# A change to a kernel

A Trainium2 kernel in raw Bass. Each change is traced through the code before it is run; then its result is given, and at the end why.

## The inputs

The reference program's inputs, by name, type and shape:

~~~text
L0_attn_x: float32 [16, 256, 128]
L0_attn_W_in: float32 [128, 256]
L0_attn_conv_x_w: float32 [4, 1, 128]
L0_attn_conv_x_b: float32 [128]
L0_attn_conv_z_w: float32 [4, 1, 128]
L0_attn_conv_z_b: float32 [128]
L0_attn_W_xdbl: float32 [128, 96]
L0_attn_W_dt: float32 [64, 128]
L0_attn_inv_dt: float32 [128]
L0_attn_D: float32 [128]
L0_attn_W_out: float32 [256, 128]
L0_attn_b_out: float32 [128]
L0_ffn_Wqkv: float32 [6, 128, 3072]
L0_ffn_q_scale: float32 [6, 64]
L0_ffn_k_scale: float32 [6, 64]
L0_ffn_Wo: float32 [6, 1024, 128]
L0_ffn_ln_g: float32 [6, 128]
L0_ffn_ln_b: float32 [6, 128]
L0_ffn_W1: float32 [6, 128, 682]
L0_ffn_b1: float32 [6, 682]
L0_ffn_W2: float32 [6, 341, 128]
L0_ffn_b2: float32 [6, 128]
~~~

## The kernel

This version passes the check below. Parts that the changes do not touch are left out, as marked.

~~~python
from contextlib import ExitStack
import numpy as np
import concourse.bass as bass
from concourse import mybir
ALU = mybir.AluOpType
ACT = mybir.ActivationFunctionType
AX_X = mybir.AxisListType.X
F32 = mybir.dt.float32
F32R = mybir.dt.float32r
P = 128
BATCH, SEQ, DIM = 16, 256, 128
TOKENS = BATCH * SEQ
GB = 2
GT = GB * SEQ
GROUPS = TOKENS // GT
TILES = TOKENS // P
DEPTH, HEADS, DH, WINDOW = 6, 16, 64, 32
INNER = HEADS * DH
PAIRS = HEADS // 2
FF = int(DIM * 4 * 2 / 3)
FCH = [(0, 128), (128, 128), (256, FF - 256)]
D_STATE, DT_RANK, D_CONV = 16, 64, 4
QK_SCALE = 8.0
MASKED = -1e30
R_LOG2 = 24
NBLK = 2 * PAIRS
STEPS = PAIRS * GB
UW = 2 * P + WINDOW
# ... lines 29 to 34 stand in the diff
NSQ = 8
KUP = float(2 ** (R_LOG2 // 2))
ITEMS = DEPTH * GROUPS
CHUNKS = 8
WC = 512
W1C = FF
ROLES = ("prev2", "prev", "cur", "next")
# ... lines 42 to 67 left out
BANK_USES = [use for step in BANK_STEPS for use in step]
BANK_OF = {use[1:3]: use[3] for use in BANK_USES}
def build(nc, x_in, W_in, W_xdbl, W_dt, W_out, mvec, Wqkv, Wo, W1, W2, lvec, tabs_c, mask_c, ident_c,
          headsum_c, statepick_c, out):
    ctx = ExitStack()
    with ctx:
        def sb(name, shape, dt=F32):
            return ctx.enter_context(nc.sbuf_tensor(name, shape, dt))
        def sem(name):
            return ctx.enter_context(nc.semaphore(name))
        xT = sb("xT", [P, TOKENS])
        rot = sb("rot", [P, 2 * PAIRS, GT])
        wide = sb("wide", [P, PAIRS, GT])
        sq = sb("sq", [P, NSQ, GT])
# ... lines 82 to 96 left out
        pr = sb("pr", [P, 4, 2, UW])
        pt = sb("pt", [P, 4, 2, 2, P + WINDOW])
        rkb = sb("rkb", [P, KSLOT, GT])
        rkb_r = rkb[:, :, :].bitcast(F32R)
        xn_h = sb("xn_h", [P, GT], F32R)
        xn_l = sb("xn_l", [P, GT], F32R)
        gg = sb("gg", [P, 3, GT])
# ... lines 104 to 107 left out
        ident = sb("ident", [P, P])
# ... lines 109 to 121 left out
        mv = sb("mv", [P, NMV])
        st = rsum[:, 0:4 * TILES].rearrange("p (a t) -> p a t", t=TILES)
        eps = sb("eps", [P, 1])
        bank = [ctx.enter_context(nc.psum_tensor(f"bank{i}", [P, GT], F32)) for i in range(8)]
        k_dram = nc.dram_tensor("k_scratch", (2, 2, 4, GT), F32, kind="Internal").ap()
        s_dram = nc.dram_tensor("s_scratch", (P, TOKENS), F32, kind="Internal").ap()
        rotw = rot[:, :, :].rearrange("p a n -> p (a n)")
        wide_f = wide[:, :, :].rearrange("p a n -> p (a n)")
        vt_f = vtok[:, :, :].rearrange("p a n -> p (a n)")
        mx = bank[1][:, UW:UW + 4].rearrange("p (t i) -> p t i", t=2)
        xtok = rotw[:, 0:TOKENS].rearrange("p (t c) -> p t c", c=DIM)
# ... lines 133 to 139 stand in the diff
        w_out = ab[:, 1, 1, 0:2 * P]
        PADW = SEQ + D_CONV - 1
# ... lines 142 to 154 stand in the diff
        ln0_mean = sem("ln0_mean")
        ln0_sq = sem("ln0_sq")
        ln0_var = sem("ln0_var")
        ln0_rstd = sem("ln0_rstd")
        ln0_xn = sem("ln0_xn")
        ln0_tr = sem("ln0_tr")
        ln0_xT = sem("ln0_xT")
        consts_made = sem("consts_made")
# ... lines 163 to 171 stand in the diff
        w_hi, w_lo = sem("w_hi"), sem("w_lo")
        lv_ok, lvq_ok = sem("lv_ok"), sem("lvq_ok")
        x_hi, x_split = sem("x_hi"), sem("x_split")
        swap_in = [sem(f"swap_in_{r}") for r in range(2)]
        qk_proj, qk_sq, qk_mul, qk_rot = sem("qk_proj"), sem("qk_sq"), sem("qk_mul"), sem("qk_rot")
        sq_part, sq_clamp, r_ln, r_exp = (sem(n) for n in ("sq_part", "sq_clamp", "r_ln", "r_exp"))
        k_kept = sem("k_kept")
        kb_in = [sem(f"kb_in_{r}") for r in range(KSLOT)]
        v_proj, v_sb = sem("v_proj"), sem("v_sb")
        rq_T, rq_sb = sem("rq_T"), sem("rq_sb")
        k_norm = sem("k_norm")
        sc_ps, sc_max, sc_bias, p_exp, p_rden, p_norm, p_T, p_Tsb, o_ps, o_sb = (
            sem(n) for n in ("sc_ps", "sc_max", "sc_bias", "p_exp", "p_rden", "p_norm", "p_T", "p_Tsb", "o_ps", "o_sb"))
        at_out, at_add = sem("at_out"), sem("at_add")
        xs_in = sem("xs_in")
        f_cen, f_xc, f_sq, f_var, f_ln, f_rstd, f_xn, f_gb, f_hi, f_split = (
            sem(f"f_{n}") for n in ("cen", "xc", "sq", "var", "ln", "rstd", "xn", "gb", "hi", "split"))
        f_g, f_gcp, f_gelu, f_a, f_h, f_dn, f_add = (sem(f"f_{n}") for n in ("g", "gcp", "gelu", "a", "h", "dn", "add"))
# ... lines 190 to 196 stand in the diff
                    g_mul, g_T, g_out]
        block = ctx.enter_context(nc.Block())
        def held(eng, n):
            if not isinstance(n, int):
                eng.to_reg(n)
            return n
        class Bases:
            def __init__(self, eng, it, credited, plain=()):
                if isinstance(it, int):
                    self.n = {m: it * m + CREDIT for m in credited}
                    self.z = {m: it * m for m in plain}
                else:
                    self.n = {m: eng.snap(it * m + CREDIT) for m in credited}
                    self.z = {m: eng.snap(it * m) for m in plain}
        def use_bank(kind, i):
            return bank[BANK_OF[kind, i]]
        def group_of(role, o):
            return o[ROLES.index(role)]
        def flow(eng, turn, credited, plain=()):
            def bases(it):
                return Bases(eng, it, credited, plain)
            def layer(l):
                with eng.Fori(0, 2) as h:
                    for k in range(2):
                        g = eng.snap(h * 2 + k)
                        it = eng.snap(h * 2 + (l * GROUPS + (2 + k)))
                        turn(bases(it), (-2, -1, 0, 1), k, (g, eng.snap(g + 1), eng.snap(g + 4)),
# ... lines 224 to 227 left out
            with eng.Fori(0, DEPTH - 1) as l:
                layer(l)
                for k, kind in enumerate(("load", "T0", "T1", "T2")):
                    turn(bases(eng.snap(l * GROUPS + (6 + k))), (-2, -1, 0, 1), k % 2,
                         ((4 + k) % GROUPS, (5 + k) % GROUPS, k % GROUPS), kind, l)
# ... lines 233 to 236 left out
            turn(bases(ITEMS), (-2, -1, None, None), 0, (6, 7, None), "", l)
            turn(bases(ITEMS + 1), (-2, None, None, None), 1, (7, None, None), "", l)
        def head_scale(t, p, b):
            m = p % 4 // 2
            return t[:, p // 4, 2 * b:2 * b + 2, p % 2, 2 * m:2 * m + 2]
        def three_pass(eng, o, wh, wl, ah, al):
# ... lines 243 to 248 stand in the diff
            return ap.rearrange("p (b t) -> p b t", b=GB)
        def qk_chunk(t, a):
            return t[:, :, :].rearrange("p (r a) c -> p r (a c)", r=2)[:, :, 2 * P * a:2 * P * a + 2 * P]
        def chunk_views(c):
            if c in (0, 2, 3, 4):
                a = max(c - 1, 0)
                return (raw[:, c % 2, :].rearrange("p (r n) -> p r n", r=2), qk_chunk(wqk_h, a), qk_chunk(wqk_l, a))
            if c in (1, 5):
                cols = slice(WC * (c // 5), WC * (c // 5) + WC)
                return raw[:, c % 2, :], wv_h[:, cols], wv_l[:, cols]
            cols = slice(FF * (c - 6), FF * (c - 6) + FF)
            return raw[:, c % 2, 0:FF], w1_h[:, cols], w1_l[:, cols]
        @block.sync
        def _(sp_e):
            sp_e.dma_start(xtok, x_in.rearrange("b (t p) c -> p (b t) c", p=P)).then_inc(xtok_in, 16)
            for dst, src in ((ident[:, :], ident_c), (w_in, W_in), (mv[:, :], mvec),
                             (w_xdbl, W_xdbl), (w_dt[0:DT_RANK, :], W_dt),
                             (w_out[:, :].rearrange("p (t c) -> p t c", t=2), W_out.rearrange("(t p) c -> p t c", p=P)),
                             (statepick[0:96, :, :], statepick_c), (lv_all[:, :], lvec),
# ... lines 268 to 276 stand in the diff
                    sp_e.wait_ge(w_lo, done)
                if c in (0, 2, 3, 4):
                    a = max(c - 1, 0)
                    for r in range(2):
                        cols = slice(INNER * r + 2 * P * a, INNER * r + 2 * P * a + 2 * P)
                        sp_e.dma_start(raw[:, c % 2, 2 * P * r:2 * P * r + 2 * P],
                                       Wqkv[bass.ds(layer, 1), :, cols].rearrange("l p n -> p (l n)"))\
                            .then_inc(raw_in[c % 2], 16)
                elif c in (1, 5):
                    c0 = 2 * INNER + WC * (c // 5)
                    sp_e.dma_start(raw[:, c % 2, :], Wqkv[bass.ds(layer, 1), :, c0:c0 + WC].rearrange("l p n -> p (l n)"))\
                        .then_inc(raw_in[c % 2], 16)
                else:
                    c0 = FF * (c - 6)
                    sp_e.dma_start(raw[:, c % 2, 0:FF], W1[bass.ds(layer, 1), :, c0:c0 + FF].rearrange("l p n -> p (l n)"))\
                        .then_inc(raw_in[c % 2], 16)
            def load_wo(layer):
                sp_e.dma_start(wo[:, :, :], Wo[bass.ds(layer, 1), :, :].rearrange("l (t p) c -> p (l t) c", p=P))\
# ... lines 295 to 300 left out
            def turn(n, o, par, gs, kind, l):
# ... lines 302 to 304 left out
                def swap(j, q):
                    made = held(sp_e, n16 + (16 * q + j + 1))
                    sp_e.wait_ge(qk_mul, made)
# ... lines 308 to 328 left out
                def shift(q):
# ... lines 330 to 332 left out
                    sp_e.dma_start(seqs(xs)[0:64], src[0:64]).then_inc(xs_in, 16)
                    sp_e.dma_start(seqs(xs)[64:128, :, 1:SEQ], src[64:128, :, 0:SEQ - 1]).then_inc(xs_in, 16)
# ... lines 335 to 360 left out
            sp_e.wait_ge(f_add, ITEMS + CREDIT)
# ... lines 362 to 364 left out
            with sp_e.Fori(0, GROUPS) as g:
                sp_e.wait_ge(g_out, g + 1 + CREDIT)
                sp_e.dma_start(ov[:, bass.ds(g * 4, 4), :], xtok[:, bass.ds(g * 4, 4), :]).then_inc(out_dma, 16)
            sp_e.wait_ge(out_dma, 16 * GROUPS)
        @block.tensor
        def _(pe):
            pe.wait_ge(consts_in, 16 * NCONST)
            pe.wait_ge(ln0_xn, 1)
            for t in range(TILES):
                if t >= 16 and t % 4 == 0:
                    pe.wait_ge(ln0_xT, t // 4 - 3)
                mm = pe.transpose(bank[t // 4 % 4][:, t % 4 * P:t % 4 * P + P], xtok[:, t, :], ident[:, :])
# ... lines 377 to 407 stand in the diff
                chunk0 = pe.snap((l + 1) * CHUNKS) if kind in ("T0", "T1", "T2") else None
                def free_bank(k):
                    reader = {"qk": (qk_sq, n16, 16), "rqT": (rq_sb, n2, 2), "wo": (at_add, n1, 1), "cen": (f_xc, n1, 1),
                              "var": (f_ln, n1, 1), "g": (f_gcp, n3, 3), "a": (f_h, n3, 3), "dn": (f_add, n1, 1)}
                    before = dict(zip(ROLES, (-3 if prev2 is not None else None, prev2, prev, cur)))
                    for b in range(k - 1, k - 1 - len(BANK_USES), -1):
                        role, what, i, bk = BANK_USES[b]
                        q = group_of(role, o) if b >= 0 else before[role]
                        if bk == BANK_USES[k][3] and q is not None:
                            read, base, per = reader[what]
                            pe.wait_ge(read, base + (q * per + i + 1))
                            return
                def q_norms(h, q, bk):
# ... lines 421 to 423 left out
                    for t in range(4):
                        mm = pe.transpose(bk[:, t * P:t * P + P], rsum[:, t * P:t * P + P], ident[:, :])
                    mm.then_inc(rq_T, 1)
                def project(j, q, bk):
                    if j == 0:
                        pe.wait_ge(x_split, n1 + (q + 1))
# ... lines 430 to 432 left out
                    three_pass(pe, bk[:, :], wqk_h[:, blk, :], wqk_l[:, blk, :],
                               xh[:, 1 - par, :, :].rearrange("p b t -> p (b t)"),
                               xl[:, 1 - par, :, :].rearrange("p b t -> p (b t)")).then_inc(qk_proj, 1)
# ... lines 436 to 452 left out
                def square_sums(k, q):
                    pe.wait_ge(qk_sq, n16 + (16 * q + 4 * k + 4))
                    if k % 2 == 0:
                        pe.wait_ge(sq_clamp, n2 + (2 * q + k // 2))
# ... lines 457 to 460 left out
                    mm.then_inc(sq_part, 1)
                def scores(s):
# ... lines 463 to 470 left out
                    for half, c, k0 in SCORE_TILES:
                        part = slice(64 * (half % 2), 64 * (half % 2) + 64)
# ... lines 473 to 502 left out
                def project_out(c, q):
                    if c == 0 and kind in ("start", "T2"):
                        pe.wait_ge(wo_in, 16 if kind == "start" else pe.snap(l * 16 + 32))
# ... lines 506 to 516 left out
                def up(half, c, q, bk):
# ... lines 518 to 523 left out
                    three_pass(pe, bk[0:cn, :], w1_h[:, cols], w1_l[:, cols], xn_h[:, :], xn_l[:, :]).then_inc((f_a, f_g)[half], 1)
                def down(c, q):
                    cn = FCH[c][1]
                    if c == 0 and kind == "first":
                        pe.wait_ge(w2_in, l * 32 + 32 if isinstance(l, int) else pe.snap(l * 32 + 32))
# ... lines 529 to 575 left out
            with pe.Fori(0, GROUPS) as g:
                pe.wait_ge(g_mul, g + 1 + CREDIT)
                pe.wait_ge(g_out, g + CREDIT)
                for t in range(4):
                    mm = pe.transpose(bank[0][:, t * P:t * P + P], ab[:, 1, 0, t * P:t * P + P], ident[:, :])
                mm.then_inc(g_T, 1)
        @block.scalar
        def _(act):
            act.wait_ge(ln0_mean, 1)
            act.activation(xsq, xtok, ACT.Square).then_inc(ln0_sq, 1)
            act.wait_ge(ln0_var, 1)
            act.activation(st[:, 2, :], st[:, 1, :], ACT.Ln).then_inc(link["act"], 1)
            act.wait_ge(link["act"], 1)
# ... lines 589 to 618 stand in the diff
                landed = held(act, total * layer + due if isinstance(layer, int) else act.snap(layer * total + due))
                settle(act)
                act.wait_ge(raw_in[c % 2], landed)
                src, hi, _ = chunk_views(c)
                act.activation(hi, src, ACT.Copy).then_inc(w_hi, 1)
            def turn(n, o, par, gs, kind, l):
                prev2, prev, cur, nxt = o
                n1, n2, n3, n4, n8, n16 = (n.n[k] for k in (1, 2, 3, 4, 8, 16))
                nl = act.snap(l + 1) if kind in ("T0", "T2") else None
                def square(j, q):
                    act.wait_ge(qk_mul, n16 + (16 * q + j + 1))
                    if j % 4 == 0 and (cur is not None or j >= 8):
                        act.wait_ge(sq_part, n4 + (4 * q + j // 4 - 1))
                    act.activation(sq[:, j % NSQ, :], use_bank("qk", j)[:, :], ACT.Square).then_inc(qk_sq, 1)
                def probabilities(s):
# ... lines 634 to 638 left out
                    for i in range(2):
                        for t in range(2):
                            cs = slice(0, P) if t == 0 else slice(P, UW)
                            ins = act.activation(pr[:, s % 4, i, cs], sm[:, s % 2, i, cs], ACT.Exp,
                                                 bias=nb[:, s, t, i:i + 1], scale=head_scale(rq, p, b)[:, t, i:i + 1],
                                                 accum_out=den[:, s, t, i:i + 1])
                    ins.then_inc(p_exp, 1)
                def copy_outputs(p, q):
# ... lines 647 to 649 left out
                    act.activation(wide[:, p, :], bank[3][:, :], ACT.Copy).then_inc(o_sb, 1)
                def copy_v(i, q):
                    c, b = i // 2, i % 2
                    act.wait_ge(v_proj, n8 + (8 * q + i + 1))
                    act.activation(vtok[:, 2 * b:2 * b + 2, c * VW:c * VW + VW],
                                   bank[3][:, :].rearrange("p (t c) -> p t c", t=2), ACT.Copy).then_inc(v_sb, 1)
                def norms(h, q, ln):
                    if q is not None:
                        act.wait_ge(sq_clamp, n2 + (2 * q + h + 1))
                        act.activation(rsum[:, :], rsum[:, :], ACT.Ln, scale=float(2 ** R_LOG2)).then_inc(r_ln, 1)
                    if ln is not None:
                        act.wait_ge(f_var, n1 + (ln + 1))
                        act.activation(xs, use_bank("var", 0)[:, :], ACT.Ln, bias=eps[:, 0:1]).then_inc(f_ln, 1)
                    if q is not None:
                        act.wait_ge(r_ln, n2 + (2 * q + h + 1))
                        act.activation(rsum[:, :], rsum[:, :], ACT.Exp, scale=-0.5).then_inc(r_exp, 1)
                    if ln is not None:
                        act.wait_ge(f_ln, n1 + (ln + 1))
                        act.activation(xs, xs, ACT.Exp, scale=-0.5).then_inc(f_rstd, 1)
                def gate(c, q):
                    cn = FCH[c][1]
                    act.wait_ge(f_g, n3 + (3 * q + c + 1))
                    act.activation(gg[0:cn, c, :], use_bank("g", c)[0:cn, :], ACT.Identity,
                                   bias=lv[0:cn, V_B1G + c:V_B1G + c + 1]).then_inc(f_gcp, 1)
                def gelu(q):
                    for c in range(3):
                        cn = FCH[c][1]
                        act.wait_ge(f_gcp, n3 + (3 * q + c + 1))
                        act.activation(gg[0:cn, c, :], gg[0:cn, c, :], ACT.Gelu).then_inc(f_gelu, 1)
# ... lines 679 to 684 left out
                for s in range(16):
# ... lines 686 to 695 left out
                    if s == 7 and prev is not None:
                        act.wait_ge(f_cen, n1 + (prev + 1))
                        act.activation(xs, use_bank("cen", 0)[:, :], ACT.Square).then_inc(f_sq, 1)
                        act.activation(xn, use_bank("cen", 0)[:, :], ACT.Copy).then_inc(f_xc, 1)
# ... lines 700 to 710 left out
                        split_high(nl, 7)
                    if nxt is not None:
                        square(s, nxt)
                    if s == 10 and prev is not None:
                        act.wait_ge(f_gb, n1 + (prev + 1))
                        act.activation(xn_h[:, :], xn, ACT.Copy).then_inc(f_hi, 1)
# ... lines 717 to 723 stand in the diff
                act.wait_ge(f_add, DEPTH * GROUPS + CREDIT)
                act.wait_ge(g_mul, g + CREDIT)
                act.activation(ab[:, 0, 0, :], xT[:, bass.ds(g * GT, GT)], ACT.Silu).then_inc(g_silu, 1)
        @block.gpsimd
# ... lines 728 to 739 stand in the diff
                z128, z256 = n.z[128], n.z[256]
                def normalise(e, q):
                    count = held(pool, n16 + (16 * q + e + 1))
                    settle(pool)
                    pool.wait_ge(p_rden, count)
                    for i in range(2):
                        for t in range(2):
                            cs = slice(0, P) if t == 0 else slice(P, UW)
                            ins = pool.tensor_scalar(pr[:, e % 4, i, cs], pr[:, e % 4, i, cs],
                                                     rden[:, e, t, i:i + 1], 1.0, ALU.mult, ALU.mult)
                    ins.then_inc(p_norm, 1)
                def rotate(j, q):
                    pool.wait_ge(swap_in[j % 2], z256 + (256 * q + 32 * (j // 2) + 32))
                    pool.wait_ge(qk_mul, n16 + (16 * q + j + 1))
                    pool.tensor_tensor(rot[:, PAIRS * (j % 2) + j // 2, :], ab[:, j % 2, 0, :], swp[:, j % 2, :],
                                       ALU.add).then_inc(qk_rot, 1)
                def scale_k(p, q):
                    pool.wait_ge(kb_in[p % KSLOT], z128 + (128 * q + 32 * (p // KSLOT) + 32))
                    pool.wait_ge(qk_rot, n16 + (16 * q + 2 * p + 2))
                    pool.tensor_tensor(rot[:, PAIRS + p, :], rot[:, PAIRS + p, :], rkb[:, p % KSLOT, :], ALU.mult)\
                        .then_inc(k_norm, 1)
                def normed(q):
# ... lines 762 to 768 left out
                    pool.tensor_tensor(xn, xn, xs, ALU.mult).then_inc(f_xn, 1)
# ... lines 770 to 773 left out
                def low(q):
                    pool.wait_ge(f_hi, n1 + (q + 1))
                    pool.tensor_tensor(xn_l[:, :], xn, xn_h[:, :].bitcast(F32), ALU.subtract).then_inc(f_split, 1)
# ... lines 777 to 796 left out
        def _(dve):
            chain = [0]
            def linked(ins):
                chain[0] += 1
                ins.then_inc(link["dve"], 1)
# ... lines 802 to 805 left out
            for pad in (pad_x, pad_z):
                dve.memset(pad[:, :, 0:1], 0.0)
                dve.memset(pad[:, :, 1 + SEQ:PADW], 0.0)
            dve.wait_ge(xtok_in, 16)
            linked(dve.tensor_reduce(st[:, 0, :], xtok, AX_X, ALU.add))
            linked(dve.tensor_scalar(st[:, 1, :], st[:, 0, :], 1.0 / DIM, None, ALU.mult))
            dve.tensor_tensor(xtok, xtok, st[:, 1, :].unsqueeze(2).to_broadcast([P, TILES, DIM]), ALU.subtract)\
                .then_inc(ln0_mean, 1)
            dve.wait_ge(ln0_sq, 1)
            linked(dve.tensor_reduce(st[:, 0, :], xsq, AX_X, ALU.add))
            dve.tensor_scalar(st[:, 1, :], st[:, 0, :], 1.0 / DIM, 1e-5, ALU.mult, ALU.add).then_inc(ln0_var, 1)
            dve.wait_ge(ln0_rstd, 1)
            dve.tensor_tensor(xtok, xtok, st[:, 3, :].unsqueeze(2).to_broadcast([P, TILES, DIM]), ALU.mult)\
                .then_inc(ln0_xn, 1)
            for q in range(GROUPS):
                dve.wait_ge(ln0_tr, q + 1)
                dve.tensor_copy(xT[:, q * GT:q * GT + GT], bank[q % 4][:, :]).then_inc(ln0_xT, 1)
            dve.wait_ge(consts_in, 16 * NCONST)
            dve.tensor_scalar(center_w[:, :], ident[:, :], 1.0 / DIM, None, ALU.subtract)
            dve.tensor_copy(pick_B[0:96, :, :], statepick[0:96, 0:D_STATE, :])
            dve.tensor_copy(pick_C[0:96, :, :], statepick[0:96, D_STATE:2 * D_STATE, :])
# ... lines 827 to 885 stand in the diff
                dve.wait_ge(w_hi, made)
                src, hi, lo = chunk_views(c)
                dve.tensor_tensor(lo, src, hi.bitcast(F32), ALU.subtract).then_inc(w_lo, 1)
            def layer_tables(layer):
                base = layer * 2 if isinstance(layer, int) else dve.snap(layer * 2)
                dve.tensor_copy(lvq[:, :], lv_all[:, bass.ds(layer * NVEC + V_QS, 2)]).then_inc(lvq_ok, 1)
                dve.wait_ge(lvq_ok, base + 1)
                for i, (c, up) in enumerate(((0, 1.0), (0, 1.0), (1, KUP), (1, KUP))):
                    ins = dve.tensor_scalar(ltab[:, i, :], tab[:, i, :], lvq[:, c:c + 1], up, ALU.mult, ALU.mult)
                ins.then_inc(lvq_ok, 1)
                dve.wait_ge(lvq_ok, base + 2)
            def layer_vectors(layer):
                dve.tensor_copy(lv[:, :], lv_all[:, bass.ds(layer * NVEC, NVEC)]).then_inc(lv_ok, 1)
                dve.wait_ge(lv_ok, layer + 1)
            def split_high_x(g, buf):
                src = seqs(xT[:, bass.ds(g * GT, GT)])
                dve.tensor_copy(xh[0:64, buf, :, :], src[0:64])
                dve.tensor_copy(xh[64:128, buf, :, 1:SEQ], src[64:128, :, 0:SEQ - 1]).then_inc(x_hi, 1)
            def split_low_x(g, buf, count, half):
                src = seqs(xT[:, bass.ds(g * GT, GT)])
                if half == 0:
                    dve.wait_ge(x_hi, count)
                    dve.tensor_tensor(xl[0:64, buf, :, :], src[0:64], xh[0:64, buf, :, :].bitcast(F32), ALU.subtract)
                else:
                    dve.tensor_tensor(xl[64:128, buf, :, 1:SEQ], src[64:128, :, 0:SEQ - 1],
                                      xh[64:128, buf, :, 1:SEQ].bitcast(F32), ALU.subtract).then_inc(x_split, 1)
            def turn(n, o, par, gs, kind, l):
# ... lines 913 to 916 left out
                def products(j, q):
                    dve.wait_ge(qk_proj, n16 + (16 * q + j + 1))
                    if cur is not None or j >= 2:
                        dve.wait_ge(qk_rot, n16 + (16 * q + j - 1))
                    for i in range(2):
                        ins = dve.tensor_tensor(seqs(ab[:, j % 2, i, :]), seqs(use_bank("qk", j)[:, :]),
                                                ltab[:, 2 * (j % 2) + i:2 * (j % 2) + i + 1, :]
                                                .to_broadcast([P, GB, SEQ]), ALU.mult)
                    ins.then_inc(qk_mul, 1)
                def scale_q(h, q):
# ... lines 927 to 930 left out
                    dve.tensor_scalar(nrq[:, h, :, :, :], src, -up, None, ALU.mult).then_inc(rq_sb, 1)
                def residual(q):
                    dve.wait_ge(at_out, n4 + (4 * q + 4))
                    dst = xT[:, bass.ds(gs[1] * GT, GT)]
                    dve.tensor_tensor(dst, dst, use_bank("wo", 0)[:, :], ALU.add).then_inc(at_add, 1)
# ... lines 936 to 943 left out
                def copy_probs(e, q):
# ... lines 945 to 948 left out
                    dve.tensor_copy(pt[:, e % 4, :, :, 0:P],
                                    bank[2][:, :].rearrange("p (i t c) -> p i t c", i=2, t=2)).then_inc(p_Tsb, 1)
                def maxima(s):
# ... lines 952 to 957 left out
                    for i in range(2):
                        for t in range(2):
                            cs = slice(0, P) if t == 0 else slice(P, UW)
                            ins = dve.tensor_tensor_reduce(sm[:, s % 2, i, cs], bank[i][:, cs], mask[:, cs],
                                                           1.0, -3e38, ALU.add, ALU.max, mx[:, t, i:i + 1])
                    ins.then_inc(sc_max, 1)
# ... lines 964 to 966 left out
                    dve.tensor_tensor(nb[:, s, :, :], mx, head_scale(nrq, p, b), ALU.mult).then_inc(sc_bias, 1)
                def clamp(h, q):
                    dve.wait_ge(sq_part, n4 + (4 * q + 2 * h + 2))
# ... lines 970 to 972 left out
                    dve.tensor_scalar(rsum[:, :], bank[7][:, :], 1e-24, None, ALU.max).then_inc(sq_clamp, 1)
                def gated(c, q):
# ... lines 975 to 977 left out
                    dve.scalar_tensor_tensor(gg[0:cn, c, :], use_bank("a", c)[0:cn, :], lv[0:cn, V_B1A + c:V_B1A + c + 1],
                                             gg[0:cn, c, :], ALU.add, ALU.mult).then_inc(f_h, 1)
# ... lines 980 to 1043 left out
            with dve.Fori(0, GROUPS) as g:
                dve.wait_ge(g_silu, g + 1)
                dve.wait_ge(g_T, g + CREDIT)
                dve.tensor_tensor(ab[:, 1, 0, :], ab[:, 0, 0, :], rotw[:, bass.ds(TOKENS + g * GT, GT)], ALU.mult)\
                    .then_inc(g_mul, 1)
                dve.wait_ge(g_T, g + 1 + CREDIT)
                dst = rotw[:, bass.ds(g * GT, GT)]
                dve.tensor_tensor(dst, dst, bank[0][:, :], ALU.add).then_inc(g_out, 1)
def constants():
# ... lines 1053 to 1058 left out
    scale = (base[None, :] ** power[:, None]).astype(np.float32)
# ... lines 1060 to 1068 left out
    wide = np.arange(P + WINDOW)[None, :] - WINDOW
# ... lines 1070 to 1114 left out
~~~

## The check

Each version is built for the chip and then run in the instruction-level simulator with its race detector on. The run must end, and the outputs must be finite and agree with the reference within bounds. A version can fail by a data race, a semaphore race, a deadlock, NaN or inf, wrong values, a read of memory that it has not written, or a refusal by the build. The simulator fills memory that was never written with NaN and refuses most reads of bytes that still belong to an earlier tile.

## Change 1, to the kernel above

~~~diff
--- before.py
+++ after.py
@@ -29,6 +29,7 @@
 V_QS, V_KS, V_G, V_B, V_B2, V_B1A, V_B1G, NVEC = 0, 1, 2, 3, 4, 5, 8, 11
 M_CXW, M_CZW, M_CXB, M_CZB, M_DT2, M_D, M_BO, NMV = 0, 4, 8, 9, 10, 11, 12, 13
 CREDIT = 1
+NH = 3
 VW = INNER // 4
 QUADS = PAIRS // 2
 KSLOT = 2
@@ -133,7 +134,8 @@
         xsq = rotw[:, TOKENS:2 * TOKENS].rearrange("p (t c) -> p t c", c=DIM)
         statepick = vt_f[:, 0:32 * P].rearrange("p (n c) -> p n c", c=P)
         pick_B, pick_C = wqk_h, wqk_l
-        xd_h, xd_l = rkb_r[0:96, 0, :], rkb_r[0:96, 1, :]
+        xd_h = (rkb_r[0:96, 0, :], xn_h[0:96, :])
+        xd_l = (rkb_r[0:96, 1, :], xn_l[0:96, :])
         w_in = ab[:, 0, 0, 0:2 * P]
         w_xdbl = ab[:, 0, 1, 0:DT_RANK + 2 * D_STATE]
         w_dt = ab[:, 1, 0, 0:P]
@@ -142,13 +144,16 @@
         pad_x = sm[:, 0, :, 0:PADW]
         pad_z = sm[:, 1, :, 0:PADW]
         ct = [rot[:, i, :] for i in range(4)]
-        u, z_act, xd, delta, du, acc, yy, dtmp = (rot[:, 4 + i, :] for i in range(8))
-        dA = [rot[:, 12 + i, :] for i in range(2)]
-        dBu = [rot[:, 14 + i, :] for i in range(2)]
-        hst = [wide[:, i, :] for i in range(2)]
-        hC = [wide[:, 2 + i, :] for i in range(2)]
-        sp = [wide[:, 4 + i, :] for i in range(2)]
-        s_out = wide[:, 6, :]
+        u, z_act, delta, du = ([rot[:, i, :], rot[:, i + 1, :]] for i in (4, 6, 9, 11))
+        xd, yy = rot[:, 8, :], rot[:, 13, :]
+        sp = [rot[:, 14 + i, :] for i in range(2)]
+        hst = [wide[:, i, :] for i in range(NH)]
+        hC = [wide[:, NH + i, :] for i in range(4)]
+        s_out = wide[:, 7, :]
+        dA = [sq[:, i, :] for i in range(3)]
+        dBu = [sq[:, 3 + i, :] for i in range(3)]
+        B_sb = [sq[:, 6 + i, :] for i in range(2)]
+        C_sb = [gg[:, i, :] for i in range(2)]
         consts_in = sem("consts_in")
         xtok_in = sem("xtok_in")
         link = {e: sem(f"{e}_link") for e in ("dve", "act")}
@@ -163,9 +168,9 @@
         m_proj, m_pad, m_conv, m_silu, m_xdbl, m_xd = (sem(f"m_{n}") for n in ("proj", "pad", "conv", "silu", "xdbl", "xd"))
         m_dt, m_soft, m_soft2, m_softl, m_delta, m_B, m_C = (
             sem(f"m_{n}") for n in ("dt", "soft", "soft2", "softl", "delta", "B", "C"))
-        m_dA, m_dBu, m_scan, m_hC, m_acc, m_y, m_s, m_sout, m_sdma = (
-            sem(f"m_{n}") for n in ("dA", "dBu", "scan", "hC", "acc", "y", "s", "sout", "sdma"))
-        m_x, m_cv, m_rl, m_du = (sem(f"m_{n}") for n in ("x", "cv", "rl", "du"))
+        m_Bs, m_Cs, m_dA, m_dBu, m_scan, m_hC, m_acc, m_y, m_s, m_sout, m_sdma = (
+            sem(f"m_{n}") for n in ("Bs", "Cs", "dA", "dBu", "scan", "hC", "acc", "y", "s", "sout", "sdma"))
+        m_cv, m_rl, m_du = (sem(f"m_{n}") for n in ("cv", "rl", "du"))
         m_xh, m_xsplit = sem("m_xh"), sem("m_xsplit")
         raw_in = [sem(f"raw_in_{r}") for r in range(2)]
         wo_in, w2_in = sem("wo_in"), sem("w2_in")
@@ -190,7 +195,7 @@
         s_in = sem("s_in")
         g_silu, g_mul, g_T, g_out, out_dma = (sem(n) for n in ("g_silu", "g_mul", "g_T", "g_out", "out_dma"))
         NCONST = 11
-        credited = [m_sout, m_conv, m_s, m_sdma, x_hi, x_split, qk_proj, qk_sq, qk_mul, qk_rot, sq_part, sq_clamp,
+        credited = [x_hi, x_split, qk_proj, qk_sq, qk_mul, qk_rot, sq_part, sq_clamp,
                     r_ln, r_exp, v_proj, v_sb, rq_T, rq_sb, k_norm, sc_ps, sc_max, sc_bias,
                     p_exp, p_rden, p_norm, p_T, p_Tsb, o_ps, o_sb, at_out, at_add, f_cen, f_xc, f_sq, f_var,
                     f_ln, f_rstd, f_xn, f_gb, f_hi, f_split, f_g, f_gcp, f_gelu, f_a, f_h, f_dn, f_add,
@@ -243,6 +248,17 @@
             eng.matmul(o, wh, ah, start=True, stop=False)
             eng.matmul(o, wl, ah, start=False, stop=False)
             return eng.matmul(o, wh, al, start=False, stop=True)
+        def after(eng, what, g, per, k):
+            if not isinstance(g, int):
+                eng.wait_ge(what, eng.snap(g * per + k))
+            elif g * per + k > 0:
+                eng.wait_ge(what, g * per + k)
+        def state_groups(eng, group):
+            group(0, 0, True)
+            with eng.Fori(0, (GROUPS - 2) // 2) as h:
+                group(eng.snap(h * 2 + 1), 1, True)
+                group(eng.snap(h * 2 + 2), 0, True)
+            group(GROUPS - 1, 1, False)
         def settle(eng):
             eng.wait_ge(consts_made, 1)
         def seqs(ap):
@@ -268,9 +284,9 @@
                              (tab[:, :, :], tabs_c), (mask[:, :], mask_c), (headsum[:, :, :], headsum_c)):
                 sp_e.dma_start(dst, src).then_inc(consts_in, 16)
             with sp_e.Fori(0, GROUPS) as g:
-                sp_e.wait_ge(m_sout, g + 1 + CREDIT)
+                sp_e.wait_ge(m_sout, g + 1)
                 sp_e.dma_start(s_dram[:, bass.ds(g * GT, GT)], s_out).then_inc(m_sdma, 16)
-            sp_e.wait_ge(m_sdma, 16 * GROUPS + CREDIT)
+            sp_e.wait_ge(m_sdma, 16 * GROUPS)
             def load_chunk(layer, c):
                 done = sp_e.snap(layer * CHUNKS + (c - 1)) if not isinstance(layer, int) else layer * CHUNKS + c - 1
                 if not isinstance(layer, int) or done > 0:
@@ -377,31 +393,59 @@
                 if t % 4 == 3:
                     mm.then_inc(ln0_tr, 1)
             pe.wait_ge(ln0_xT, GROUPS)
-            with pe.Fori(0, GROUPS) as g:
-                pe.wait_ge(m_x, g + 1)
-                pe.wait_ge(m_sout, g + CREDIT)
-                pe.matmul(bank[0][:, :], w_in[:, 0:P], dtmp, start=True, stop=True).then_inc(m_proj, 1)
-                pe.matmul(bank[1][:, :], w_in[:, P:2 * P], dtmp, start=True, stop=True).then_inc(m_proj, 1)
-                pe.wait_ge(m_silu, g * 2 + 1)
-                pe.matmul(bank[2][0:96, :], w_xdbl, u, start=True, stop=True).then_inc(m_xdbl, 1)
-                pe.wait_ge(m_xd, g + 1)
-                pe.matmul(bank[3][:, :], w_dt[0:DT_RANK, :], xd[0:DT_RANK, :], start=True, stop=True).then_inc(m_dt, 1)
-                pe.wait_ge(m_xsplit, g + 1)
+            def prelude(part, g, par):
+                if part == "proj":
+                    for i in range(2):
+                        after(pe, m_pad, g, 2, i - 1)
+                        pe.matmul(bank[i][:, :], w_in[:, i * P:i * P + P], xT[:, bass.ds(g * GT, GT)], start=True,
+                                  stop=True).then_inc(m_proj, 1)
+                if part == "xdbl":
+                    after(pe, m_silu, g, 2, 1)
+                    after(pe, m_xsplit, g, 1, 0)
+                    pe.matmul(bank[2][0:96, :], w_xdbl, u[par], start=True, stop=True).then_inc(m_xdbl, 1)
+                if part == "dt":
+                    after(pe, m_xd, g, 1, 1)
+                    after(pe, m_soft, g, 1, 0)
+                    after(pe, m_rl, g, 1, 0)
+                    pe.matmul(bank[3][:, :], w_dt[0:DT_RANK, :], xd[0:DT_RANK, :], start=True, stop=True)\
+                        .then_inc(m_dt, 1)
+            def add_state(n, g):
+                after(pe, m_hC, g, D_STATE, n + 1)
+                if n == 0:
+                    after(pe, m_y, g, 1, 0)
+                pe.matmul(bank[7][:, :], ident[:, :], hC[n % 4], start=(n == 0), stop=(n == D_STATE - 1)).then_inc(m_acc, 1)
+            def state_out(g, par):
+                after(pe, m_y, g, 1, 1)
+                after(pe, m_sout, g, 1, 0)
+                pe.matmul(bank[6][:, :], w_out[:, 0:P], yy, start=True, stop=False)
+                pe.matmul(bank[6][:, :], w_out[:, P:2 * P], z_act[par], start=False, stop=True).then_inc(m_s, 1)
+            def group(g, par, more):
+                before = g - 1 if isinstance(g, int) else pe.snap(g - 1)
+                following = g + 1 if isinstance(g, int) else pe.snap(g + 1)
+                after(pe, m_xsplit, g, 1, 1)
                 for n in range(D_STATE):
-                    if n >= 2:
-                        pe.wait_ge(m_dBu, g * D_STATE + n - 1)
-                    pe.matmul(bank[4 + n % 2][:, :], pick_B[0:96, n, :], xd_h, start=True, stop=False)
-                    pe.matmul(bank[4 + n % 2][:, :], pick_B[0:96, n, :], xd_l, start=False, stop=True).then_inc(m_B, 1)
-                    if n >= 2:
-                        pe.wait_ge(m_hC, g * D_STATE + n - 1)
-                    pe.matmul(bank[6 + n % 2][:, :], pick_C[0:96, n, :], xd_h, start=True, stop=False)
-                    pe.matmul(bank[6 + n % 2][:, :], pick_C[0:96, n, :], xd_l, start=False, stop=True).then_inc(m_C, 1)
-                pe.wait_ge(m_y, g + 1)
-                pe.wait_ge(m_silu, g * 2 + 2)
-                pe.matmul(bank[2][:, :], w_out[:, 0:P], yy, start=True, stop=False)
-                pe.matmul(bank[2][:, :], w_out[:, P:2 * P], z_act, start=False, stop=True).then_inc(m_s, 1)
+                    after(pe, m_Bs, g, D_STATE, n)
+                    pe.matmul(bank[4][:, :], pick_B[0:96, n, :], xd_h[par], start=True, stop=False)
+                    pe.matmul(bank[4][:, :], pick_B[0:96, n, :], xd_l[par], start=False, stop=True).then_inc(m_B, 1)
+                    after(pe, m_Cs, g, D_STATE, n)
+                    pe.matmul(bank[5][:, :], pick_C[0:96, n, :], xd_h[par], start=True, stop=False)
+                    pe.matmul(bank[5][:, :], pick_C[0:96, n, :], xd_l[par], start=False, stop=True).then_inc(m_C, 1)
+                    if n >= 3:
+                        add_state(n - 3, g)
+                    elif not isinstance(g, int) or g > 0:
+                        add_state(n + 13, before)
+                    if n == 4 and (not isinstance(g, int) or g > 0):
+                        state_out(before, 1 - par)
+                    if more and n in (1, 8, 11):
+                        prelude({1: "proj", 8: "xdbl", 11: "dt"}[n], following, 1 - par)
+            for part in ("proj", "xdbl", "dt"):
+                prelude(part, 0, 0)
+            state_groups(pe, group)
+            for n in (13, 14, 15):
+                add_state(n, GROUPS - 1)
+            state_out(GROUPS - 1, 1)
             pe.wait_ge(consts_made, 1)
-            pe.wait_ge(m_sout, GROUPS + CREDIT)
+            pe.wait_ge(m_sout, GROUPS)
             def turn(n, o, par, gs, kind, l):
                 prev2, prev, cur, nxt = o
                 n1, n2, n3, n4, n8, n16 = (n.n[k] for k in (1, 2, 3, 4, 8, 16))
@@ -589,30 +633,58 @@
             act.activation(st[:, 3, :], st[:, 2, :], ACT.Exp, scale=-0.5).then_inc(ln0_rstd, 1)
             act.wait_ge(consts_in, 16 * NCONST)
             act.wait_ge(consts_made, 1)
-            with act.Fori(0, GROUPS) as g:
-                for i, pad in enumerate((pad_x, pad_z)):
-                    act.wait_ge(m_proj, g * 2 + (i + 1))
-                    act.wait_ge(m_conv, g * 2 + CREDIT)
-                    act.activation(pad[:, :, 1:1 + SEQ], seqs(bank[i][:, :]), ACT.Copy).then_inc(m_pad, 1)
-                for i, o in enumerate((u, z_act)):
-                    act.wait_ge(m_conv, g * 2 + (i + 1) + CREDIT)
-                    act.wait_ge(m_s, g + CREDIT)
-                    act.activation(o, ct[i], ACT.Silu).then_inc(m_silu, 1)
-                act.preload_act_table_set("natural_log_exp_and_others")
-                act.wait_ge(m_dt, g + 1)
-                act.activation(sp[0], bank[3][:, :], ACT.Abs, bias=mv[:, M_DT2:M_DT2 + 1]).then_inc(m_soft, 1)
-                act.wait_ge(m_soft, g + 1)
-                act.activation(sp[1], sp[0], ACT.Exp, scale=-1.0).then_inc(m_soft2, 1)
-                act.wait_ge(m_soft2, g + 1)
-                act.activation(sp[0], sp[1], ACT.Ln, bias=1.0).then_inc(m_softl, 1)
-                act.wait_ge(m_delta, g + 1)
+            def prelude(part, g, par):
+                if part == "pads":
+                    for i, pad in enumerate((pad_x, pad_z)):
+                        after(act, m_proj, g, 2, i + 1)
+                        after(act, m_conv, g, 2, i - 1)
+                        act.activation(pad[:, :, 1:1 + SEQ], seqs(bank[i][:, :]), ACT.Copy).then_inc(m_pad, 1)
+                if part == "silu":
+                    after(act, m_y, g, 1, -1)
+                    after(act, m_s, g, 1, -1)
+                    for i, o in enumerate((u[par], z_act[par])):
+                        after(act, m_conv, g, 2, i + 1)
+                        act.activation(o, ct[i], ACT.Silu).then_inc(m_silu, 1)
+                    act.preload_act_table_set("natural_log_exp_and_others")
+                if part == "xd":
+                    after(act, m_xdbl, g, 1, 1)
+                    after(act, m_dt, g, 1, 0)
+                    act.activation(xd[0:96, :], bank[2][0:96, :], ACT.Copy).then_inc(m_xd, 1)
+                    act.activation(xd_h[par], bank[2][0:96, :], ACT.Copy).then_inc(m_xh, 1)
+                if part == "soft":
+                    after(act, m_dt, g, 1, 1)
+                    after(act, m_delta, g, 1, 0)
+                    act.activation(sp[0], bank[3][:, :], ACT.Abs, bias=mv[:, M_DT2:M_DT2 + 1]).then_inc(m_soft, 1)
+                    after(act, m_soft, g, 1, 1)
+                    act.activation(sp[1], sp[0], ACT.Exp, scale=-1.0).then_inc(m_soft2, 1)
+                    after(act, m_soft2, g, 1, 1)
+                    act.activation(sp[0], sp[1], ACT.Ln, bias=1.0).then_inc(m_softl, 1)
+            def state_out(g):
+                after(act, m_s, g, 1, 1)
+                after(act, m_sdma, g, 16, 0)
+                act.activation(s_out, bank[6][:, :], ACT.Identity, bias=mv[:, M_BO:M_BO + 1]).then_inc(m_sout, 1)
+            def group(g, par, more):
+                before = g - 1 if isinstance(g, int) else act.snap(g - 1)
+                following = g + 1 if isinstance(g, int) else act.snap(g + 1)
+                after(act, m_delta, g, 1, 1)
                 for n in range(D_STATE):
-                    if n >= 2:
-                        act.wait_ge(m_scan, g * D_STATE + (n - 1))
-                    act.activation(dA[n % 2], delta, ACT.Exp, scale=-float(n + 1)).then_inc(m_dA, 1)
-                act.wait_ge(m_s, g + 1 + CREDIT)
-                act.wait_ge(m_sdma, g * 16 + CREDIT)
-                act.activation(s_out, bank[2][:, :], ACT.Identity, bias=mv[:, M_BO:M_BO + 1]).then_inc(m_sout, 1)
+                    after(act, m_B, g, D_STATE, n + 1)
+                    after(act, m_dBu, g, D_STATE, n - 1)
+                    act.activation(B_sb[n % 2], bank[4][:, :], ACT.Copy).then_inc(m_Bs, 1)
+                    after(act, m_scan, g, D_STATE, n - 2)
+                    act.activation(seqs(dA[(n + par) % 3])[:, :, 1:SEQ], seqs(delta[par])[:, :, 1:SEQ], ACT.Exp,
+                                   scale=-float(n + 1)).then_inc(m_dA, 1)
+                    after(act, m_C, g, D_STATE, n + 1)
+                    after(act, m_hC, g, D_STATE, n - 1)
+                    act.activation(C_sb[n % 2], bank[5][:, :], ACT.Copy).then_inc(m_Cs, 1)
+                    if n == 5 and (not isinstance(g, int) or g > 0):
+                        state_out(before)
+                    if more and n in (2, 7, 9, 12):
+                        prelude({2: "pads", 7: "silu", 9: "xd", 12: "soft"}[n], following, 1 - par)
+            for part in ("pads", "silu", "xd", "soft"):
+                prelude(part, 0, 0)
+            state_groups(act, group)
+            state_out(GROUPS - 1)
             def split_high(layer, c):
                 total = 112 if c % 2 == 0 else 80
                 due = {0: 32, 2: 64, 4: 96, 6: 112, 1: 16, 3: 48, 5: 64, 7: 80}[c]
@@ -717,7 +789,7 @@
             act.preload_act_table_set("natural_log_exp_and_others")
             for c in range(CHUNKS):
                 if c == 0:
-                    act.wait_ge(m_sout, GROUPS + CREDIT)
+                    act.wait_ge(m_sout, GROUPS)
                 split_high(0, c)
             flow(act, turn, (1, 2, 3, 4, 8, 16))
             with act.Fori(0, GROUPS) as g:
@@ -728,12 +800,24 @@
         def _(pool):
             for i, c in enumerate(credited):
                 pool.memset(credit[:, i:i + 1], 0.0).then_inc(c, CREDIT)
-            with pool.Fori(0, GROUPS) as g:
-                for n in range(1, D_STATE):
-                    pool.wait_ge(m_hC, g * D_STATE + (n + 1))
-                    if n > 1:
-                        pool.wait_ge(m_acc, g * (D_STATE - 1) + (n - 1))
-                    pool.tensor_tensor(acc, hC[0] if n == 1 else acc, hC[n % 2], ALU.add).then_inc(m_acc, 1)
+            def weigh(n, g, par):
+                after(pool, m_scan, g, D_STATE, n + 1)
+                after(pool, m_Cs, g, D_STATE, n + 1)
+                after(pool, m_acc, g, D_STATE, n - 3)
+                pool.tensor_tensor(hC[n % 4], hst[(n + par) % NH], C_sb[n % 2], ALU.mult).then_inc(m_hC, 1)
+            def group(g, par, more):
+                before = g - 1 if isinstance(g, int) else pool.snap(g - 1)
+                after(pool, m_du, g, 1, 1)
+                for n in range(D_STATE):
+                    after(pool, m_Bs, g, D_STATE, n + 1)
+                    after(pool, m_scan, g, D_STATE, n - 2)
+                    pool.tensor_tensor(dBu[(n + par) % 3], du[par], B_sb[n % 2], ALU.mult).then_inc(m_dBu, 1)
+                    if n >= 1:
+                        weigh(n - 1, g, par)
+                    elif not isinstance(g, int) or g > 0:
+                        weigh(D_STATE - 1, before, 1 - par)
+            state_groups(pool, group)
+            weigh(D_STATE - 1, GROUPS - 1, 1)
             def turn(n, o, par, gs, kind, l):
                 prev2, prev, cur, nxt = o
                 n1, n2, n8, n16 = (n.n[k] for k in (1, 2, 8, 16))
@@ -827,59 +911,63 @@
             dve.tensor_scalar(mv[:, M_DT2:M_DT2 + 1], mv[:, M_DT2:M_DT2 + 1], 2.0, None, ALU.mult).then_inc(consts_made, 1)
             dve.wait_ge(consts_made, 1)
             dve.wait_ge(ln0_xT, GROUPS)
-            with dve.Fori(0, GROUPS) as g:
-                g16 = dve.snap(g * D_STATE)
-                dve.wait_ge(m_s, g + CREDIT)
-                dve.tensor_copy(dtmp, xT[:, bass.ds(g * GT, GT)]).then_inc(m_x, 1)
-                for i, (pad, w0, b0) in enumerate(((pad_x, M_CXW, M_CXB), (pad_z, M_CZW, M_CZB))):
-                    dve.wait_ge(m_pad, g * 2 + (i + 1))
-                    dve.tensor_scalar(seqs(ct[2 + i]), pad[:, :, 0:SEQ], mv[:, w0:w0 + 1], mv[:, b0:b0 + 1],
-                                      ALU.mult, ALU.add).then_inc(m_cv, 1)
-                    for k in range(1, D_CONV):
+            for i in range(3):
+                dve.memset(seqs(dA[i])[:, :, 0:1], 0.0)
+            def prelude(part, g, par):
+                if part[:4] == "conv":
+                    i, k0 = int(part[4]), int(part[5])
+                    pad, w0, b0 = ((pad_x, M_CXW, M_CXB), (pad_z, M_CZW, M_CZB))[i]
+                    if k0 == 0:
+                        after(dve, m_pad, g, 2, i + 1)
+                        dve.tensor_scalar(seqs(ct[2 + i]), pad[:, :, 0:SEQ], mv[:, w0:w0 + 1], mv[:, b0:b0 + 1],
+                                          ALU.mult, ALU.add).then_inc(m_cv, 1)
+                        after(dve, m_silu, g, 2, i - 1)
+                    for k in (1,) if k0 == 0 else (2, 3):
                         src, dst = (ct[2 + i], ct[i]) if k % 2 else (ct[i], ct[2 + i])
-                        dve.wait_ge(m_cv, g * 6 + (i * 3 + k))
+                        after(dve, m_cv, g, 6, i * 3 + k)
                         ins = dve.scalar_tensor_tensor(seqs(dst), pad[:, :, k:k + SEQ], mv[:, w0 + k:w0 + k + 1],
                                                        seqs(src), ALU.mult, ALU.add)
                         ins.then_inc(m_cv if k < D_CONV - 1 else m_conv, 1)
-                dve.wait_ge(m_xdbl, g + 1)
-                dve.tensor_copy(xd[0:96, :], bank[2][0:96, :]).then_inc(m_xd, 1)
-                dve.wait_ge(m_xd, g + 1)
-                dve.tensor_copy(xd_h, xd[0:96, :]).then_inc(m_xh, 1)
-                dve.wait_ge(m_xh, g + 1)
-                dve.tensor_tensor(xd_l, xd[0:96, :], xd_h.bitcast(F32), ALU.subtract).then_inc(m_xsplit, 1)
-                dve.wait_ge(m_dt, g + 1)
-                dve.wait_ge(m_soft, g + 1)
-                dve.tensor_scalar(delta, bank[3][:, :], mv[:, M_DT2:M_DT2 + 1], 0.0, ALU.add, ALU.max).then_inc(m_rl, 1)
-                dve.wait_ge(m_softl, g + 1)
-                dve.wait_ge(m_rl, g + 1)
-                dve.tensor_tensor(delta, delta, sp[0], ALU.add).then_inc(m_delta, 1)
-                dve.wait_ge(m_delta, g + 1)
-                dve.tensor_tensor(du, delta, u, ALU.mult).then_inc(m_du, 1)
-                dve.wait_ge(m_du, g + 1)
-                def emit(n):
-                    dve.wait_ge(m_C, g16 + (n + 1))
-                    dve.wait_ge(m_scan, g16 + (n + 1))
-                    if n >= 2:
-                        dve.wait_ge(m_acc, g * (D_STATE - 1) + max(1, n - 2))
-                    dve.tensor_tensor(hC[n % 2], hst[n % 2], bank[6 + n % 2][:, :], ALU.mult).then_inc(m_hC, 1)
+                if part == "xlow":
+                    after(dve, m_xh, g, 1, 1)
+                    dve.tensor_tensor(xd_l[par], bank[2][0:96, :], xd_h[par].bitcast(F32), ALU.subtract)\
+                        .then_inc(m_xsplit, 1)
+                if part == "relu":
+                    after(dve, m_dt, g, 1, 1)
+                    dve.tensor_scalar(delta[par], bank[3][:, :], mv[:, M_DT2:M_DT2 + 1], 0.0, ALU.add, ALU.max)\
+                        .then_inc(m_rl, 1)
+                if part == "delta":
+                    after(dve, m_softl, g, 1, 1)
+                    after(dve, m_rl, g, 1, 1)
+                    dve.tensor_tensor(delta[par], delta[par], sp[0], ALU.add).then_inc(m_delta, 1)
+                    after(dve, m_delta, g, 1, 1)
+                    dve.tensor_tensor(du[par], delta[par], u[par], ALU.mult).then_inc(m_du, 1)
+            def skip(g, par):
+                after(dve, m_acc, g, D_STATE, D_STATE)
+                after(dve, m_s, g, 1, 0)
+                dve.scalar_tensor_tensor(yy, u[par], mv[:, M_D:M_D + 1], bank[7][:, :], ALU.mult, ALU.add).then_inc(m_y, 1)
+            PARTS = {3: ("conv00",), 4: ("conv02",), 5: ("conv10",), 6: ("conv12",), 10: ("xlow",), 12: ("relu",),
+                     14: ("delta",)}
+            def group(g, par, more):
+                before = g - 1 if isinstance(g, int) else dve.snap(g - 1)
+                following = g + 1 if isinstance(g, int) else dve.snap(g + 1)
                 for n in range(D_STATE):
-                    dve.wait_ge(m_B, g16 + (n + 1))
-                    if n >= 2:
-                        dve.wait_ge(m_hC, g16 + (n - 1))
-                    dve.tensor_tensor(dBu[n % 2], du, bank[4 + n % 2][:, :], ALU.mult).then_inc(m_dBu, 1)
-                    if n >= 1:
-                        emit(n - 1)
-                    dve.wait_ge(m_dBu, g16 + (n + 1))
-                    dve.wait_ge(m_dA, g16 + (n + 1))
-                    for b in range(GB):
-                        cs = slice(b * SEQ, b * SEQ + SEQ)
-                        ins = dve.tensor_tensor_scan(hst[n % 2][:, cs], dA[n % 2][:, cs], dBu[n % 2][:, cs], 0.0,
-                                                     ALU.mult, ALU.add)
-                    ins.then_inc(m_scan, 1)
-                emit(D_STATE - 1)
-                dve.wait_ge(m_acc, (g + 1) * (D_STATE - 1))
-                dve.scalar_tensor_tensor(yy, u, mv[:, M_D:M_D + 1], acc, ALU.mult, ALU.add).then_inc(m_y, 1)
-            dve.wait_ge(m_sout, GROUPS + CREDIT)
+                    after(dve, m_dA, g, D_STATE, n + 1)
+                    after(dve, m_dBu, g, D_STATE, n + 1)
+                    after(dve, m_hC, g, D_STATE, n - 2)
+                    dve.tensor_tensor_scan(hst[(n + par) % NH], dA[(n + par) % 3], dBu[(n + par) % 3], 0.0,
+                                           ALU.mult, ALU.add).then_inc(m_scan, 1)
+                    if n == 2 and (not isinstance(g, int) or g > 0):
+                        skip(before, 1 - par)
+                    if more:
+                        for part in PARTS.get(n, ()):
+                            prelude(part, following, 1 - par)
+            for n in sorted(PARTS):
+                for part in PARTS[n]:
+                    prelude(part, 0, 0)
+            state_groups(dve, group)
+            skip(GROUPS - 1, 1)
+            dve.wait_ge(m_sout, GROUPS)
             def split_low(layer, c):
                 made = held(dve, layer * CHUNKS + c + 1 if isinstance(layer, int) else dve.snap(layer * CHUNKS + (c + 1)))
                 settle(dve)
~~~

### Trace

1. Hunks in order.
   - `NH = 3` is added.
   - `xd_h`/`xd_l` become pairs, the second members in `xn_h`/`xn_l`.
   - `u, z_act, delta, du` become pairs in `rot` 4-7 and 9-12. `xd` is rot 8, `yy` rot 13, `sp` rot 14-15.
   - `hst` (3) and `hC` (4) use wide 0-6, and `s_out` is wide 7.
   - `dA`, `dBu` (3 each) and `B_sb` (2) fill sq 0-7; `C_sb` uses gg 0-1.
   - Semaphores `m_Bs`, `m_Cs` are new and `m_x` goes. Four names leave `credited`.
   - Helpers `after` and `state_groups` are added.
   - SP waits on `m_sout` and `m_sdma` without CREDIT.
   - PE is pipelined over groups: banks 4 and 5 for B and C, bank 7 for the state sum, bank 6 for output.
   - ACT copies B and C to SBUF and computes `dA`. Pool does the `dBu` and `hC` products. DVE scans, convolves and does `skip`.

2. Group order. GROUPS = 4096/512 = 8. `group(0,0)`, then h = 0..2 gives (1,1),(2,0),(3,1),(4,0),(5,1),(6,0), then `group(7,1)`. Every group runs once with par = g mod 2. The flag `more` is False only for the last, so no prelude for group 8 is made.

3. Credit. The four removed semaphores now start at 0. SP waits `m_sout` g+1 and `16*GROUPS`; ACT waits `after(act, m_sdma, g, 16, 0)`, with no wait for g = 0. PE, ACT and DVE finish on `m_sout` = 8. The counts agree, eight increments in all.

4. Deadlock, a middle group.
   - "proj" for g+1 is at PE n=1, "pads" at ACT n=2, conv00 at DVE n=3, conv12 at n=6, "silu" at ACT n=7.
   - "xdbl" is at PE n=8, "xd" at ACT n=9, "xlow" at DVE n=10, "dt" at PE n=11, "soft" at ACT n=12, "relu" at DVE n=12, "delta" at DVE n=14.
   - ACT issues `dA` 12 before "soft", and DVE scans 12 before "relu", so neither blocks the other. `skip(before)` at DVE n=2 needs `m_acc` 16g, which PE gives at n=2 from `hC` 15. Pool makes that at its n=0.
   - "silu" for g+1 needs `m_y` and `m_s` = g, given at DVE n=2 and PE n=4. No cycle appears.

5. State sum. `add_state(n)` starts bank 7 at n=0 after `m_y` g, and stops at 15. At PE n=3 of group g the new start waits for `skip(g-1)`. `weigh(n)` waits `m_acc` 16g+n-3, index n-4, matching four `hC` slots. The single open accumulation group in bank 7 is intact.

6. B and C copies. `B_sb[n%2]` waits `m_dBu` 16g+n-1, index n-2: right for two slots. `C_sb` waits `m_hC` in the same way. PE rewrites bank 4 after `m_Bs` 16g+n, and bank 5 after `m_Cs`. Pool reads only SBUF, as its missing PSUM access requires.

7. Scan over 512 columns in one instruction: the carry between the two sequences must be cut. DVE zeroes column 0 of each sequence in all three `dA`, and ACT writes only `1:SEQ`. The factor at column 256 is 0, so the state restarts. This closes.

8. Rotation by three: `(n + par) % 3`. Even to odd: n=15 uses slot 0, and the next n=0 uses 1. Odd to even, g=1 to g=2: n=14 uses 15%3 = 0 and n=15 uses 16%3 = 1. Then g=2 has n=0 in slot 0 and n=1 in slot 1. Reuse distance is 2 here, while the waits allow for 3. Do other waits cover the gap?

9. `hst`: scan n=0 of g=2 overwrites slot 0, read by `weigh(14, 1)`. The scan waits `m_hC` 30, which covers only up to n=13. It also waits `m_dBu` 33, and that product follows `weigh(14)` on Pool. Each Pool core works through its share in order, so 33 implies it is done. Scan n=1 waits `m_dBu` 34, behind `weigh(15)`. Closed.

10. `dBu`: Pool n=0 waits `m_du` 3, whose instruction follows scan 14 on the DVE FIFO. Pool n=1 comes after `weigh(15, before)`, which waited `m_scan` 32. Closed.

11. `dA`, n=0 of g=2: slot 0 was read by scan 14 of g=1. ACT waits `m_delta` 3, produced after scan 14 on DVE. Closed.

12. `dA`, n=1 of g=2: slot 1 is read by scan 15 of g=1, whose increment brings `m_scan` to 32. ACT waits `after(act, m_scan, g, D_STATE, n - 2)` = 31.
    - The other waits by then: `m_B` 34 and `m_C` 33 reach back to PE work that waited at most `m_hC` 30 (`add_state(13)`). `m_dBu` 32 is Pool's product 15, which waited `m_scan` 30. `m_hC` 31 is `weigh(14)`, which waited `m_scan` 31. `m_delta` 3 precedes scan 15.
    - None implies `m_scan` 32. The write of `dA[1]` and the read by scan 15 are unordered, and the same holds at g=4 and g=6.

13. Bank 3. The removed DVE code had `dve.wait_ge(m_soft, g + 1)` before the relu. The new "relu" waits only `after(dve, m_dt, g, 1, 1)`, then reads `bank[3]`. ACT's "soft" waits the same `m_dt` and reads `bank[3]` for `ACT.Abs`. Is there another edge between them? For g=0 DVE comes from "xlow" (`m_xh`) and ACT from `xd_h`; both then wait only for `m_dt` 1 (ACT's `m_delta` 0 is skipped). The Trainium skill's PSUM page says that ScalarE and VectorE reads of one bank and quadrant at once collide too, reads against reads included. Here both engines are released by one increment on the first group, over all 128 partitions.

14. Bank 2 by contrast: ACT reads it twice, and DVE's "xlow" waits `m_xh`, given by the second read. It is ordered. PE rewrites it after `m_xsplit`. Banks 0 and 1: `m_pad` orders PE after ACT. Bank 7: `m_acc` 16 before `skip`, `m_y` before the new start. Bank 6: `m_s`, then `m_sout`.

15. Double buffers: `u` and `z_act` for g+1 wait `m_y` and `m_s` of g-1. `xd` is rewritten after `m_dt`, and `yy` after `m_s`. Values look right: delta, softplus and D-skip keep their formulas.

16. Weighing: arithmetic and progress hold. The strongest finding is the pair of unordered reads of bank 3 by ACT and DVE in the first prelude. The second is the write of `dA[1]` at even groups against scan 15, a true write-after-read with no order. Both are data races; the forecast is a report by the race detector before any output is compared.

Verdict before the run: it fails with a data race (chance of passing: 14 in 100).

### Result

The version failed with a data race.

~~~text
PsumBankConflict: PSUM bank conflict (core 0): Activation READ(bank3) and the earlier DVE READ(bank3) both use PSUM bank 3, partitions 0-31, and nothing orders them: the earlier instruction is DVE instruction #38 and engine Activation is only synchronized with DVE instructions through #36.
Prior Instruction I-18531 : DVE TensorScalarPtr wait:S[m_dt]>=1 out=[dt.float32@rot_set+4608:[[8192, 128], [1, 512]]] in=[dt.float32@bank3_set:[[512, 128], [1, 512]], dt.float32@mv_set+10:[[13, 128], [1, 1]], 0] op0=AluOpType.add reverse0=False op1=AluOpType.max reverse1=False apply_transpose=False is_tensor_scalar_addr=False is_scalar_tensor_tensor=False is_tensor_tensor_scan=False negate_second_output=False  update:S[m_rl]++1
Current Instruction I-10503 : ACT Activation wait:S[m_dt]>=1 out=[dt.float32@rot_set+7168:[[8192, 128], [1, 512]]] in=[dt.float32@bank3_set:[[512, 128], [1, 512]], dt.float32@mv_set+10:[[13, 128], [1, 1]], 1, 0] func=ActivationFunctionType.Abs  update:S[m_soft]++1
~~~

## Trying a fix

Step 13 found this: I-18531 is the "relu" read and I-10503 the ACT.Abs read, both released by m_dt 1 on bank 3. Waiting for m_soft in "relu" restores their order. Step 12's dA overwrite needs m_scan 16g, so the dA wait is raised at n = 0 and 1.

~~~diff
--- before.py
+++ after.py
@@ -672,5 +672,5 @@
                     after(act, m_dBu, g, D_STATE, n - 1)
                     act.activation(B_sb[n % 2], bank[4][:, :], ACT.Copy).then_inc(m_Bs, 1)
-                    after(act, m_scan, g, D_STATE, n - 2)
+                    after(act, m_scan, g, D_STATE, max(n - 2, min(n - 1, 0)))
                     act.activation(seqs(dA[(n + par) % 3])[:, :, 1:SEQ], seqs(delta[par])[:, :, 1:SEQ], ACT.Exp,
                                    scale=-float(n + 1)).then_inc(m_dA, 1)
@@ -935,4 +935,5 @@
                 if part == "relu":
                     after(dve, m_dt, g, 1, 1)
+                    after(dve, m_soft, g, 1, 1)
                     dve.tensor_scalar(delta[par], bank[3][:, :], mv[:, M_DT2:M_DT2 + 1], 0.0, ALU.add, ALU.max)\
                         .then_inc(m_rl, 1)
~~~

The Abs increment now precedes the DVE read, and m_delta already keeps the next Abs behind the previous relu. The dA waits become 16g-1 and 16g at n = 0 and 1, covering scans 14 and 15 of the group before. Neither scan depends on the next group's dA, and Abs needs only m_dt and the earlier m_delta, so no cycle appears. A hidden alias in lines left out remains the main risk. Chance of passing: 77 in 100.

The patched version passed the check.

The run confirms that the patched version passes; it was not run on a chip. The `m_soft` wait cures the bank 3 fault. The raised `m_scan` wait was never tested alone. It is needed at n = 1 of groups 2, 4 and 6. At n = 0 `m_delta` already covers it, and at n = 1 of odd groups 16g - 1 would do.

## Why change 1 failed

The deciding rule is in the message and in the Trainium skill's PSUM page: two engines may not touch one bank and quadrant at once, reads against reads included. In the passing kernel `dve.wait_ge(m_soft, g + 1)` in front of the relu kept these reads apart. The page measured an error status and mostly wrong data for colliding reads, so a chip is harmed whenever the two overlap.

The trace in hindsight. Steps 13 and 12 decided it. The run stopped at bank 3, so no run showed the second race by itself.

Step 12 has one false number: "Pool's product 15, which waited `m_scan` 30". Its own wait is 16 + 15 - 2 = 29; the 30 comes from `weigh(13)`, earlier on the same queue. Since 30 is still short of 32, the finding stands: at g = 2, n = 1, ACT waits for 31 while scan 15 of g = 1 reads the same `dA[1]`. In the patched version that wait is 32, which counts scan 15.

To carry over. When a serial loop is split into per-engine preludes, list each removed wait and check whether it alone kept two engines apart on one PSUM bank and quadrant, two reads included. When slots rotate by `(n + par) % 3` over 16 steps, recount the reuse distance at the group border in both parities.
